# A change to a kernel

A Trainium2 kernel in raw Bass. Each change is traced through the code before it is run; then its result is given, and at the end why.

## The inputs

From the reference program:

~~~python
kernel_name = 'mk_gnn_ffn_d2_gnn_r16_2277e5'
~~~

The reference program's inputs, by name, type and shape:

~~~text
x: float32 [3125, 256]
src: int32 [100000]
dst: int32 [100000]
L0_gnn_W1: float32 [256, 256]
L0_gnn_a_src1: float32 [8, 32]
L0_gnn_a_dst1: float32 [8, 32]
L0_gnn_b1: float32 [256]
L0_gnn_W2: float32 [256, 256]
L0_gnn_a_src2: float32 [1, 256]
L0_gnn_a_dst2: float32 [1, 256]
L0_gnn_b2: float32 [256]
L0_ffn_gamma: float32 [256]
L0_ffn_beta: float32 [256]
L0_ffn_Wr: float32 [256, 8]
L0_ffn_br: float32 [8]
L0_ffn_W1: float32 [8, 256, 512]
L0_ffn_b1: float32 [8, 512]
L0_ffn_W2: float32 [8, 512, 256]
L0_ffn_b2: float32 [8, 256]
L1_gnn_Wq: float32 [256, 256]
L1_gnn_bq: float32 [256]
L1_gnn_Wk: float32 [256, 256]
L1_gnn_bk: float32 [256]
L1_gnn_Wv: float32 [256, 256]
L1_gnn_bv: float32 [256]
L1_gnn_Wp: float32 [256, 256]
L1_gnn_bp: float32 [256]
L1_gnn_ln_g: float32 [256]
L1_gnn_ln_b: float32 [256]
L1_gnn_W1: float32 [1024, 256]
L1_gnn_b1: float32 [1024]
L1_gnn_W2: float32 [256, 1024]
L1_gnn_b2: float32 [256]
L1_ffn_sW1: float32 [256, 256]
L1_ffn_sb1: float32 [256]
L1_ffn_sW2: float32 [256, 128]
L1_ffn_sb2: float32 [128]
L1_ffn_sW3: float32 [128, 256]
L1_ffn_sb3: float32 [256]
L1_ffn_eW1: float32 [4, 256, 128]
L1_ffn_eb1: float32 [4, 128]
L1_ffn_eW2: float32 [4, 128, 64]
L1_ffn_eb2: float32 [4, 64]
L1_ffn_eW3: float32 [4, 64, 256]
L1_ffn_eb3: float32 [4, 256]
L1_ffn_gW: float32 [256, 4]
L1_ffn_gb: float32 [4]
~~~

## The kernel

This version passes the check below. Parts that the changes do not touch are left out, as marked.

~~~python
from contextlib import ExitStack
import concourse.bass as bass
from concourse import mybir
P = 128
N = 3125
NT = -(-N // P)
NP = NT * P
LAST = N - (NT - 1) * P
F = 256
KF = F // P
HEADS = 8
E = 100000
EP = 125
EJ = E // EP
KEYS = 1024
CELLS = NP * NP
CH = 400
NCH = NP // CH
NB = NCH * NT
PAD = 16384000
STEPS = 1024
ST = 5
# ... lines 23 to 26 left out
NTC = NT // TC
# ... lines 28 to 35 left out
class Chain:
    def __init__(self, eng, sem):
        self.eng, self.sem, self.n, self.base = eng, sem, 0, 0
    def __call__(self, ins):
        ins.then_inc(self.sem, 1)
        self.n += 1
        self.eng.wait_ge(self.sem, self.base + self.n)
class Core:
    def __init__(self, nc, ctx):
        self.nc, self.ctx, self.count, self.used = nc, ctx, 0, []
    def lasting_sem(self, name):
        self.count += 1
        return self.nc.alloc_semaphore(name=f"{name}_{self.count}")
    def sem(self, name):
        self.count += 1
        self.used.append(self.nc.alloc_semaphore(name=f"{name}_{self.count}"))
        return self.used[-1]
# ... lines 53 to 61 left out
    def sb(self, ctx, name, shape, dt=F32):
        self.count += 1
        return ctx.enter_context(self.nc.sbuf_tensor(f"{name}_{self.count}", shape, dt))
    def ps(self, ctx, name, shape, dt=F32):
        self.count += 1
        return ctx.enter_context(self.nc.psum_tensor(f"{name}_{self.count}", shape, dt))
MERGES = 17
ROW_BITS = 10
SET = 16
TURN = 4
TWO = 2
BANKS = 5
BANK_MODULI = (5, 7, 8, 9)
BANK_UNITS = (2016, 1800, 945, 280)
BANK_PERIOD = 2520
# ... lines 77 to 86 stand in the diff
    H, D = HEADS, F // HEADS
    NG = -(-NT // 4)
    with ExitStack() as ctx:
        ids = core.sb(ctx, "edge_ids", [P, 2, EJ + NT], I32)
        part = core.sb(ctx, "parts", [P, 3, EJ + NT], I32)
        low = core.sb(ctx, "key_low", [P, EJ + NT])
        other = core.sb(ctx, "keys_other", [P, KEYS])
# ... lines 94 to 115 left out
        rows = core.ps(ctx, "by_row", [P, 2, 512])
        flip = core.ps(ctx, "flip", [P, 2, 512])
        proj = core.ps(ctx, "proj", [P, 2, 512])
        s_pad, s_ids, s_num, s_dve, s_sign, s_diag, s_cmp, s_cols, s_rows, s_high = (core.sem(n) for n in (
# ... lines 120 to 124 left out
        s_w, s_w2, s_wx, s_proj, s_h, s_far, s_top, s_all, s_bias, s_exp = (core.sem(n) for n in (
# ... lines 126 to 129 left out
        def compare(out, lo, hi, m):
            o = pairs(out[:, :], m)
            nc.vector.tensor_tensor(o[:, :, 0, :], lo, hi, ALU.min).then_inc(s_cmp, 1)
            nc.vector.tensor_tensor(o[:, :, 1, :], lo, hi, ALU.max).then_inc(s_cmp, 1)
        def tiles_of(n):
            return range(4 * n, min(4 * n + 4, NT))
        with nc.Block() as block:
            @block.sync
            def _(sp):
# ... lines 139 to 141 left out
                sp.wait_ge(s_pad, 2)
                for r, e in enumerate((a["src"], a["dst"])):
                    sp.dma_start(ids[0:EP, r, 0:EJ], e.rearrange("(p j) -> p j", p=EP)).then_inc(s_ids, 16)
                sp.wait_ge(s_xpad, 1)
                for c in range(NTC):
                    first, whole = c * TC, TC if c < NTC - 1 else TC - 1
                    sp.dma_start(X[:, first:first + whole, :],
                                 a["x"][first * P:(first + whole) * P, :].rearrange("(t p) f -> p t f", p=P)).then_inc(s_x[c], 16)
                sp.dma_start(X[0:LAST, NT - 1, :], a["x"][(NT - 1) * P:N, :]).then_inc(s_x[NTC - 1], 16)
                sp.dma_start(g2.wx[:, :, 0:F], a["L0_gnn_W2"].rearrange("(k p) n -> p k n", p=P)).then_inc(s_w2, 16)
# ... lines 152 to 159 left out
            def _(pool):
                nc.gpsimd.iota(row[:, 0:1], pattern=[[0, 1]], base=0, channel_multiplier=1).then_inc(s_num, 1)
                for r in range(2):
                    nc.gpsimd.iota(ids[:, r, EJ:EJ + NT], pattern=[[1, NT]], base=0, channel_multiplier=NT).then_inc(s_num, 1)
                nc.gpsimd.memset(ident[:, :], 0.0).then_inc(s_id, 1)
                nc.gpsimd.memset(g.beyond, 0.0)
                pool.wait_ge(s_id, 1)
                nc.gpsimd.affine_select(out=ident[:, :], in_=ident[:, :], compare_op=ALU.not_equal, fill=1.0,
                                        base=0, pattern=[[-1, P]], channel_multiplier=1).then_inc(s_id, 1)
                nc.gpsimd.memset(pad[:, :], 0.0).then_inc(s_far, 1)
                pool.wait_ge(s_far, 1)
                nc.gpsimd.affine_select(out=pad[:, :], in_=pad[:, :], compare_op=ALU.is_ge, fill=-1e30, base=N - 1,
                                        pattern=[[-P, NT]], channel_multiplier=-1).then_inc(s_far, 1)
# ... lines 173 to 178 stand in the diff
            @block.scalar
            def _(act):
                def normalize(n):
                    for t in tiles_of(n):
                        nc.scalar.activation(normed[:, t % 8, :], X[:, t, :], ACT.Identity, scale=std[:, t:t + 1], bias=shift[:, t:t + 1]
                                             ).then_inc(s_norm, 1)
                def turn(n):
                    m = len(tiles_of(n)) * P
                    for k in range(KF):
                        act.wait_ge(s_flip, KF * n + k + 1)
                        nc.scalar.copy(XT[:, k, 4 * n * P:4 * n * P + m], flip[:, k, 0:m]).then_inc(s_turn, 1)
                def take_h(n):
                    for t in tiles_of(n):
                        act.wait_ge(s_proj, t + 1)
                        nc.scalar.copy(h[:, t, :], proj[:, t % 2, 0:F + H]).then_inc(s_h, 1)
# ... lines 194 to 208 left out
                for q in range(TURNS):
# ... lines 210 to 214 left out
                    nc.scalar.copy(high[:, :], rows[:, 1, :]).then_inc(s_high, 1)
# ... lines 216 to 222 left out
            def _(pe):
                def turn(n):
# ... lines 225 to 273 left out
            def _(dve):
# ... lines 275 to 279 left out
                def greatest():
                    dve.wait_ge(s_h, NT)
                    dve.wait_ge(s_far, 2)
# ... lines 283 to 295 left out
                def messages(i):
                    dve.wait_ge(s_exp, 2 * H)
                    two = slice(2 * i, 2 * i + 2)
                    nc.vector.tensor_tensor(g.msg[:, :, two, 0:D], h[:, :, 2 * i * D:(2 * i + 2) * D].rearrange("p t (h d) -> p t h d", h=2),
                                            av[:, :, two].unsqueeze(3).to_broadcast([P, NT, 2, D]), ALU.mult)
                    link(nc.vector.tensor_copy(g.msg[:, :, two, D], av[:, :, two]))
                def before_columns(q):
# ... lines 303 to 306 left out
                    elif q < 2 + H // 2:
                        messages(q - 2)
                def before_rows(q):
                    if q == 0:
# ... lines 311 to 318 stand in the diff
                link(nc.vector.tensor_scalar(row[:, 1:2], row[:, 0:1], 1, None, ALU.logical_shift_right))
                link(nc.vector.tensor_tensor(row[:, 2:3], row[:, 0:1], row[:, 1:2], ALU.bitwise_xor))
                for q in range(TURNS):
                    nc.vector.tensor_scalar(bit[:, q:q + 1], row[:, 2:3], q, 1, ALU.logical_shift_right, ALU.bitwise_and)
# ... lines 323 to 325 left out
                times_a(0, g.wx, g.wx[:, :, F:F + H], H)
                times_a(1, g.wx, wd[:, :, :], H)
                nc.vector.tensor_copy(g.wdb[:, :, :, :], wd[:, :, :].unsqueeze(3).to_broadcast([P, KF, H, P])).then_inc(s_wx, 1)
                dve.wait_ge(s_ids, 32)
                link(nc.vector.tensor_scalar(part[:, 0, :], ids[:, 1, :], 2622, None, ALU.mult))
                link(nc.vector.tensor_scalar(part[:, 1, :], part[:, 0, :], 20, None, ALU.logical_shift_right))
# ... lines 332 to 340 stand in the diff
                        dve.wait_ge(s_x[t // TC], 16 if t < NT - TC else 32)
                    nc.vector.bn_stats(out=stats[:, t, :], in_=X[:, t, :]).then_inc(s_stats, 1)
                for t in range(NT):
                    dve.wait_ge(s_stats, t + 1)
# ... lines 345 to 348 left out
                link(nc.vector.tensor_scalar(other[:, :], other[:, :], sign[:, TURNS:TURNS + 1], None, ALU.mult))
# ... lines 350 to 354 left out
                for k in range(1, MERGES + 1):
                    q = k - ROW_BITS - 1
                    for j in range(q, -1, -1):
                        b, out, m = (keys, other, 1 << j) if n % 2 else (other, keys, 1 << j)
                        if j == q:
                            before_columns(q)
                            for half in range(2):
                                dve.wait_ge(s_cols, 2 * q + half + 1)
                                dve.wait_ge(s_high, 3 * q + half + 1)
                                o, lo = pairs(out[:, half * 512:(half + 1) * 512], m), pairs(cols[:, half, :], m)[:, :, 0, :]
                                hi = high[:, half * 256:(half + 1) * 256].rearrange("p (g m) -> p g m", m=m)
# ... lines 366 to 373 left out
                    for j in range(min(k, ROW_BITS) - 1, -1, -1):
                        b, out, m = (keys, other, 1 << j) if n % 2 else (other, keys, 1 << j)
                        if q >= 0 and j == ROW_BITS - 1:
# ... lines 377 to 379 left out
                            compare(out, rows[:, 0:1, :], high[:, :].unsqueeze(1), m)
                        else:
                            dve.wait_ge(s_cmp, 2 * n)
                            hi = pairs(b[:, :], m)[:, :, 1, ::-1] if j == k - 1 else pairs(b[:, :], m)[:, :, 1, :]
                            compare(out, pairs(b[:, :], m)[:, :, 0, :], hi, m)
# ... lines 385 to 391 stand in the diff
    I32, F16 = mybir.dt.int32, mybir.dt.float16
    with ExitStack() as ctx:
        count16 = core.sb(ctx, "step_number_16", [P, STEPS], F16)
        ones16 = core.sb(ctx, "ones_16", [P, P], BF16)
        lasti = core.sb(ctx, "last_key", [P, 2, G], I32)
        last = core.sb(ctx, "last_block", [P, 2, G])
        past = place[:, 4 * STEPS:8 * STEPS].bitcast(BF16).rearrange("p (g n) -> p g n", g=G)
        ended = core.sb(ctx, "tile_ends_by", [P, G, NB], BF16)
        tnow = core.sb(ctx, "tile_of_step", [P, STEPS], F16)
        pick = place[:, 0:4 * STEPS].rearrange("p (g n) -> p g n", g=4)
        block_of = core.sb(ctx, "block_of_step", [P, STEPS])
        word = core.sb(ctx, "packed", [1, STEPS // TURN])
        rel = core.sb(ctx, "key_in_block", [P, STEPS], I32)
        cut = core.sb(ctx, "cut", [P, 2, STEPS], I32)
        tps = core.ps(ctx, "tile_counts", [P, 2, 512])
        bps = core.ps(ctx, "block_counts", [P, 512])
# ... lines 408 to 413 stand in the diff
                for g in range(G):
                    pe.wait_ge(s_past, g + 1)
                    for h in range(2):
                        ins = nc.tensor.matmul(tps[:, h, 0:H], ones16[:, :], past[:, g, h * H:(h + 1) * H],
                                               start=(g == 0), stop=(g == G - 1))
                ins.then_inc(s_tps, 1)
                for g in range(G):
                    pe.wait_ge(s_ended, g + 1)
                    ins = nc.tensor.matmul(bps[:, 0:NB], ones16[:, :], ended[:, g, :], start=(g == 0), stop=(g == G - 1))
# ... lines 423 to 432 stand in the diff
                nc.vector.memset(ones16[:, :], 1.0)
                link(nc.vector.tensor_copy(lasti[:, 0, :], keys[:, P - 1::P]))
                nc.vector.tensor_copy(count16[:, :], count[:, :])
                link(nc.vector.tensor_scalar(lasti[:, 1, :], lasti[:, 0, :], 16, None, ALU.logical_shift_right))
                link(nc.vector.tensor_copy(last[:, 0, :], lasti[:, 1, :]))
                link(nc.vector.tensor_tensor(last[:, 1, :], last[:, 0, :], tile[:, :], ALU.add))
                for g in range(G):
                    nc.vector.tensor_scalar(past[:, g, :], count16[:, :], last[:, 1, g:g + 1], None, ALU.is_gt).then_inc(s_past, 1)
                for g in range(G):
                    nc.vector.tensor_scalar(ended[:, g, :], count16[:, 0:NB], last[:, 0, g:g + 1], None, ALU.is_ge
                                            ).then_inc(s_ended, 1)
                dve.wait_ge(s_tps, 1)
                link(nc.vector.tensor_copy(tnow[:, :].rearrange("p (h n) -> p h n", h=2), tps[:, :, 0:H]))
# ... lines 446 to 452 stand in the diff
                pick_tile(4)
                link(nc.vector.tensor_scalar(cut[0:1, 0, :], block_of[0:1, :], 205.0, None, ALU.mult))
                pick_tile(5)
                link(nc.vector.tensor_scalar(cut[0:1, 1, :], cut[0:1, 0, :], 10, None, ALU.logical_shift_right))
                pick_tile(6)
                link(nc.vector.scalar_tensor_tensor(out=cut[0:1, 0, :], in0=cut[0:1, 1, :], scalar=float(-BANKS),
# ... lines 459 to 461 left out
                bank, block = cut[0:1, 0, :].rearrange(four, s=TURN), block_of[0:1, :].rearrange(four, s=TURN)
                link(nc.vector.tensor_scalar(word[:, :], block[:, :, TURN - 1], 1.0, float(NB + BANKS), ALU.add, ALU.min))
                link(nc.vector.tensor_scalar(word[:, :], word[:, :], float(FREE_UNIT), float(BANK_PERIOD), ALU.mult, ALU.add))
                for s in range(TURN):
# ... lines 466 to 473 stand in the diff
                    out=rel[:, :].rearrange("p (h n) -> p h n", h=2), in0=block_of[:, :].rearrange("p (h n) -> p h n", h=2),
                    scalar=-65536.0, in1=kps[:, :, 0:H], op0=ALU.mult, op1=ALU.add))
                link(nc.vector.tensor_scalar(cut[:, 0, :], rel[:, :], 7, None, ALU.arith_shift_right))
                link(nc.vector.tensor_scalar(cut[:, 1, :], rel[:, :], P - 1, None, ALU.bitwise_and))
# ... lines 478 to 542 stand in the diff
                for b in range(BANKS):
# ... lines 544 to 581 stand in the diff
        keys = core.sb(ctx, "keys", [P, KEYS])
# ... lines 583 to 594 stand in the diff
def load_counts(core, sp, cbuf, s_c, s_used, per, start=0):
    nc, C = core.nc, core.C
    rows = C[0:CELLS, 0:1].rearrange("(l t p d) o -> l p t (d o)", t=ST, p=P, d=NP)
    def load(slot, part, cols):
        sp.dma_start(cbuf[:, slot, :, :], rows[part][:, :, cols]).then_inc(s_c[slot], 16)
    def round_of_two(i, parts):
        for m in parts:
            sp.wait_ge(s_used, i * 2 * per + (m + 1) * (per // NL) + start)
            n = m + 2
            load(n % 2, n % NL, bass.ds((2 * i + n // NL) * CH, CH))
# ... lines 605 to 609 left out
def wait_counts(eng, s_c, i, u, part):
    n = u * NL + part
    eng.wait_ge(s_c[n % 2], (i * NL + n // 2 + 1) * 16)
def stage_gat_aggregate(core, g, b, H, g2):
    nc, XT = core.nc, core.XT
    D = F // H
    Q, PARTS, CP = 2, 4, 391
# ... lines 617 to 626 left out
    rows = core.C[0:CELLS, 0:1].rearrange("(t p d) o -> t p (d o)", p=P, d=NP)
    with ExitStack() as ctx:
# ... lines 629 to 638 left out
        acc = core.ps(ctx, "acc", [P, PARTS, 512])
# ... lines 640 to 662 left out
        def message(t, j):
            first = (t * H + j) * g.step
# ... lines 665 to 667 left out
        def make_row(r, n):
            q, part = divmod(n, PARTS)
            first = columns(r) + part * CP
# ... lines 671 to 682 left out
        def copy_sums(act, r):
# ... lines 684 to 686 left out
            for half in range(2):
                act.wait_ge(s_used, ((r + 1) * NT - 1) * USED_T + half + 1)
                nc.scalar.copy(sums[:, 2 * half:2 * half + 2, :], acc[:, 2 * half:2 * half + 2, 0:CP]).then_inc(s_free, 1)
        def spread_out(queue, r, raw, stacked, spread_in, raw_before):
            queue.wait_ge(s_free, 2 * r + 2)
# ... lines 692 to 730 left out
        def add_elu(dve, r):
            first = columns(r)
# ... lines 733 to 754 left out
        def read_h(act, t):
            act.wait_ge(s_proj, t + 1)
            nc.scalar.copy(g2.msg[:, t, :], slot(t)).then_inc(s_h, 1)
# ... lines 758 to 760 left out
        def last_elu(dve):
# ... lines 762 to 765 left out
            for i in range(2):
                part = last_piece(i)
                nc.vector.tensor_tensor(y[:, part], y[:, part], den[:, part], ALU.mult).then_inc(s_div, 1)
            for i in range(2):
                part = last_piece(i)
                out = XT[:, last_k, columns(LAST_R) + part.start:columns(LAST_R) + part.stop]
                dve.wait_ge(s_div, GROUPS + i)
                nc.vector.tensor_scalar(out, y[:, part], bcol[:, last_k:last_k + 1], 0.0, ALU.add, ALU.max).then_inc(s_last, 1)
                dve.wait_ge(s_last, 2 * i + 1)
                dve.wait_ge(s_elu, 3 * (GROUPS - 1) + 2 * i + 2)
                nc.vector.scalar_tensor_tensor(out=out, in0=ey[:, part], scalar=-1.0, in1=out, op0=ALU.add, op1=ALU.add).then_inc(s_last, 1)
        def last_exp(act, i):
            part = last_piece(i)
            before = 3 * (GROUPS - 1) + 2 * i
            act.wait_ge(s_div, GROUPS + i)
            nc.scalar.activation(ey[:, part], y[:, part], ACT.Relu, bias=nbcol[:, last_k:last_k + 1], scale=-1.0).then_inc(s_elu, 1)
            act.wait_ge(s_elu, before + 1)
            nc.scalar.activation(ey[:, part], ey[:, part], ACT.Exp, scale=-1.0).then_inc(s_elu, 1)
        with nc.Block() as block:
            @block.sync
            def _(sp):
                sp.dma_start(bcol[:, :], b.rearrange("(k p) -> p k", p=P), allow_slow_non_contiguous=True).then_inc(s_b, 16)
                for T in range(ROUNDS * NT):
                    r, t = divmod(T, NT)
                    if T >= CR:
                        sp.wait_ge(s_w, (T - CR + 1) * W_T)
                    sp.dma_start(cbuf[:, T % CR, :], rows[t][:, columns(r):columns(r) + CW]).then_inc(s_c[T % CR], 16)
                spread_out(sp, LAST_R, l_raw, l_stack, l_spread, 0)
                bring_home(sp, LAST_R, l_home, l_wide, 0)
            @block.tensor
            def _(pe):
# ... lines 797 to 800 left out
                for r in range(ROUNDS):
                    for t in range(NT):
# ... lines 803 to 809 left out
                        for half in range(2):
                            if t == 0 and r:
                                pe.wait_ge(s_free, 2 * (r - 1) + half + 1)
# ... lines 813 to 852 left out
            def _(pool):
                for r in range(LAST_R):
                    spread_out(pool, r, s_raw, s_stack, s_spread, r * Q * 16)
                    bring_home(pool, r, s_home, s_wide, r * 16)
# ... lines 857 to 897 left out
class GatOneHead:
    def __init__(self, core, ctx):
        self.wx = core.sb(ctx, "wx", [P, KF, F + 1])
        self.wdb = core.sb(ctx, "w_dst_columns", [P, KF, 1, P])
        place = core.sb(ctx, "weights_then_messages", [P, 24 * CH])
        self.place = place
        self.msg = place[:, 0:NT * (F + 1)].rearrange("p (t f) -> p t f", f=F + 1)
        self.elu = place[:, NT * (F + 1):NT * (F + 1) + 2 * TC * F].rearrange("p (s t f) -> p s t f", s=2, f=F)
class Routing:
    def __init__(self, core, ctx, a):
        self.gb = core.sb(ctx, "gamma_beta", [P, 2, KF])
        self.place = core.sb(ctx, "logits_values_ids", [P, 3 * NT * 8])
        self.logits, self.vals, ids = (self.place[:, i * NT * 8:(i + 1) * NT * 8].rearrange("p (t e) -> p t e", e=8) for i in range(3))
        self.ids = ids.bitcast(U32)
        self.wq = self.place[:, 0:KF * F].rearrange("p (k f) -> p k f", f=F)
        self.bq = self.place[:, KF * F:KF * F + KF]
        self.num = core.sb(ctx, "numbers", [P, P])
# ... lines 915 to 917 left out
        self.before = core.sb(ctx, "lower_ones", [P, P], BF16)
        self.every = core.sb(ctx, "ones_16", [P, P], BF16)
        self.rows = core.nc.dram_tensor("normed_rows", (NP, F), F32, kind="Internal").ap()
def stage_gat_one_head(core, g, b, a, route):
# ... lines 922 to 927 left out
    gb, L, vals, ids = route.gb, route.logits, route.vals, route.ids
    with ExitStack() as ctx:
# ... lines 930 to 947 left out
        s_const, s_const16 = core.sem("numbers_made"), core.sem("numbers_16_made")
        wr = core.sb(ctx, "w_router", [P, KF, NE])
        brb = core.sb(ctx, "b_router", [P, NE])
        acc = core.ps(ctx, "acc", [P, TC, 512])
# ... lines 952 to 954 left out
        (s_b, s_rt, s_row, s_exp, s_rho, s_w, s_used, s_inv, s_raw, s_relu, s_ey, s_elu, s_x, s_stats, s_mean, s_var, s_std, s_scale,
         s_norm, s_flip, s_xt, s_lg, s_logit, s_top, s_index, s_store, s_first, s_pad, s_es, s_all, s_bias, s_av, s_msg) = (core.sem(n) for n in (
# ... lines 957 to 1026 left out
        def read_sums(dve, i):
            dve.wait_ge(s_used, (i + 1) * NT)
            nc.vector.reciprocal(inv[:, :], acc[:, :, F]).then_inc(s_inv, 1)
# ... lines 1030 to 1066 left out
        def add_bias(dve, i):
            dve.wait_ge(s_lg, i + 1)
            nc.vector.tensor_tensor(L[:, i * TC:(i + 1) * TC, :], flip[:, 0:TC * NE].rearrange("p (t e) -> p t e", e=NE),
                                    brb[:, :].unsqueeze(1).to_broadcast([P, TC, NE]), ALU.add).then_inc(s_logit, 1)
# ... lines 1071 to 1074 left out
        def index(dve, i):
            for t in range(i * TC, (i + 1) * TC):
                dve.wait_ge(s_top, t + 1)
                nc.vector.max_index(ids[:, t, :], vals[:, t, :], L[:, t, :]).then_inc(s_index, 1)
        def find_greatest(dve):
            dve.wait_ge(s_pad, 2)
# ... lines 1081 to 1084 left out
            nc.vector.tensor_tensor(es[:, :], msg[:, :, F], most[:, :].to_broadcast([P, NT]), ALU.min).then_inc(s_bias, 1)
# ... lines 1086 to 1089 left out
        def make_messages(dve, n):
            m = msg[:, n * ST:(n + 1) * ST, 0:F]
            nc.vector.tensor_tensor(m, m, av[:, n * ST:(n + 1) * ST].unsqueeze(2).to_broadcast([P, ST, F]), ALU.mult).then_inc(s_msg, 1)
        with nc.Block() as block:
            @block.gpsimd
            def _(pool):
                nc.gpsimd.memset(pad[:, :], 0.0).then_inc(s_pad, 1)
                pool.wait_ge(s_pad, 1)
                nc.gpsimd.affine_select(out=pad[:, :], in_=pad[:, :], compare_op=ALU.is_ge, fill=-1e30, base=N - 1,
                                        pattern=[[-P, NT]], channel_multiplier=-1).then_inc(s_pad, 1)
                pool.wait_ge(s_es, 2)
                nc.gpsimd.partition_all_reduce(most[:, :], top_es[:, :], P, RMAX).then_inc(s_all, 1)
                nc.gpsimd.iota(route.num[:, :], pattern=[[1, P]], base=0, channel_multiplier=0,
                               allow_small_or_imprecise_dtypes=True).then_inc(s_const, 1)
                for j in range(2):
                    nc.gpsimd.iota(parts[:, j, :], pattern=[[1, NT]], base=TILES + j * NT, channel_multiplier=0,
                                   allow_small_or_imprecise_dtypes=True).then_inc(s_const, 1)
                nc.gpsimd.iota(parts[:, 2, :], pattern=[[0, NT]], base=0, channel_multiplier=1,
                               allow_small_or_imprecise_dtypes=True).then_inc(s_const, 1)
                nc.gpsimd.iota(route.spare[:, :], pattern=[[P, TILES]], base=0, channel_multiplier=1,
                               allow_small_or_imprecise_dtypes=True).then_inc(s_const, 1)
                pool.wait_ge(s_const16, 1)
                nc.gpsimd.affine_select(out=route.before[:, :], in_=route.every[:, :], compare_op=ALU.is_ge, fill=0.0, base=-1,
                                        pattern=[[1, P]], channel_multiplier=-1).then_inc(s_const, 1)
            @block.sync
            def _(sp):
                rows = core.C[0:CELLS, 0:1].rearrange("(l t p d) o -> l p t (d o)", t=ST, p=P, d=NP)
                sp.dma_start(cbuf[:, 0, 0, :], rows[0][:, 0, 0:TN]).then_inc(s_first, 16)
                sp.dma_start(cbuf[:, 0, 1:ST, :], rows[0][:, 1:ST, 0:TN]).then_inc(s_c[0], 16)
                for n in range(1, NL):
                    sp.dma_start(cbuf[:, n, :, :], rows[n][:, :, 0:TN]).then_inc(s_c[n], 16)
# ... lines 1121 to 1136 left out
            def _(pe):
# ... lines 1138 to 1159 left out
                done = (NTC - 1) * TC
# ... lines 1161 to 1168 left out
            def _(act):
                act.wait_ge(s_bias, 3)
                nc.scalar.activation(av[:, :], es[:, :], ACT.Exp, bias=bias[:, 0:1], scale=0.2).then_inc(s_av, 1)
                nc.scalar.activation(kap[:, :], es[:, :], ACT.Exp, bias=bias[:, 1:2], scale=0.8).then_inc(s_av, 1)
                make_rho(act, 0)
                for i in range(NTC):
                    if i:
                        elu_exp(act, i - 1)
                        root(act, i - 1)
                        turn_rows(act, i - 1)
                    if i + 1 < NTC:
                        make_rho(act, i + 1)
                elu_exp(act, NTC - 1)
                root(act, NTC - 1)
                turn_rows(act, NTC - 1)
            @block.vector
            def _(dve):
# ... lines 1186 to 1215 left out
                last = NTC - 1
# ... lines 1217 to 1225 left out
TILES = (2 * NP + 8 * (P - 1)) // P
EXPERT_STEP = 1024
EXPERT_OF_TILE = "made on the chip from eight counts of routed nodes, 0 to 7 times the step"
# ... lines 1229 to 1232 left out
def stage_experts(core, a, arena, route, parked):
    nc, XT, X, ident, C = core.nc, core.XT, core.X, core.ident, core.C
    W1, b1, W2, b2 = a["L0_ffn_W1"], a["L0_ffn_b1"], a["L0_ffn_W2"], a["L0_ffn_b2"]
    NE, _, HID = W1.shape
# ... lines 1237 to 1242 left out
    place = XT[:, :, :].rearrange("p k n -> p (k n)")
    XG_AT = 5 * HID + YR * F
    prep = arena[:, KF * NP:KF * NP + NT * 4 * 96]
    HOT_AT = S2 * TILES // 2
    RANK_AT = HOT_AT + S2 * NE
# ... lines 1248 to 1254 left out
    rows_in, gb, L, vals, ids = route.rows, route.gb, route.logits, route.vals, route.ids
    rows_out = nc.dram_tensor("expert_rows", (SPARE + 2 * NP, F), F32, kind="Internal").ap()
    diag = bass.AP(C.tensor, 0, [[NP + 1, NP], [1, 1]]).rearrange("(p t) o -> p t o", p=P)
    with ExitStack() as ctx:
# ... lines 1259 to 1275 left out
        hot = prep[:, HOT_AT:RANK_AT].rearrange("p (j t e) -> p j t e", j=2, e=NE)
        both = core.sb(ctx, "chosen_either", [P, NT + 1, NE], BF16)
        before, every, num, num16, parts, spare = route.before, route.every, route.num, route.num16, route.parts16, route.spare
        many = core.sb(ctx, "tiles_i", [P, 3, NE], I32)
        first = core.sb(ctx, "first_row", [P, 2, 5 + NE])
# ... lines 1281 to 1290 left out
        lo = XT[:, 0, 0:S2 * P // 2].bitcast(BF16).rearrange("p (s n) -> p s n", n=P)
        hi = prep[:, 0:HOT_AT].bitcast(BF16).rearrange("p (s n) -> p s n", n=TILES)
        named = XT[:, 1, 0:S2 * TILES].bitcast(BF16).rearrange("p (s u n) -> p s u n", u=2, n=TILES)
        part = core.sb(ctx, "node_part", [P, 4, TILES])
# ... lines 1295 to 1371 left out
            def _(pool):
                pool.wait_ge(s_node, 1)
                def gather(j):
                    nc.gpsimd.indirect_dma_start(out=xg[:, j % GX, :], out_offset=None, in_=rows_in[:, :],
                                                 in_offset=bass.IndirectOffsetOnAxis(node[:, j:j + 1], 0)).then_inc(s_g[j % GX], 16)
                for j in range(GX):
                    gather(j)
                nc.gpsimd.memset(msg[:, :, :, HD:2 * HD], 1.0).then_inc(s_one, 1)
                pool.wait_ge(s_node, 2)
                for j in range(TILES):
                    pool.wait_ge(s_y, j + 1)
                    nc.gpsimd.indirect_dma_start(out=rows_out[:, :], out_offset=bass.IndirectOffsetOnAxis(home[:, j:j + 1], 0),
                                                 in_=yb[:, j % YR, :], in_offset=None).then_inc(s_st[j % YR], 16)
                    if j + GX < TILES:
                        pool.wait_ge(s_flip, j + 1)
                        gather(j + GX)
                for u in range(YR):
                    pool.wait_ge(s_st[u], (TILES - u + YR - 1) // YR * 16)
# ... lines 1390 to 1692 left out
def stage_attention(core, a, kT, msg, tw, route):
    nc, XT = core.nc, core.XT
    D, Q = 32, 4
# ... lines 1696 to 1702 left out
    PARTS = 64
    SPREAD = Q * CA // PARTS
    IN_X = Q * 2 * CA
    rows = core.C[0:CELLS, 0:1].rearrange("(t p d) o -> t p (d o)", p=P, d=NP)
# ... lines 1707 to 1722 left out
        sums, den, num = rest[:, 0:2, :], rest[:, 2, :], rest[:, 3, :]
# ... lines 1724 to 1728 left out
        acc = core.ps(ctx, "acc", [P, 2, 512])
        sc = core.ps(ctx, "scores", [P, SR, 2, 512])
        s_c = [core.sem("counts_in") for _ in range(CR)]
        s_ten, s_sc, s_read, s_ex, s_cl, s_w, s_used, s_free, s_low, s_inv, s_y = (core.sem(n) for n in (
            "clip_set", "pairs_made", "pairs_read", "bounded_exps_made", "exps_bounded", "w_made", "w_used",
            "acc_read", "sums_bounded", "inverted", "y_done"))
# ... lines 1735 to 1846 left out
            def _(sp):
                for U in range(UNITS):
                    r, t = divmod(U, NT)
                    if U >= CR:
                        sp.wait_ge(s_w, (U - CR) // 2 + 1)
                    sp.dma_start(counts(U)[:, 0, :], rows[t][:, columns(r)]).then_inc(s_c[U % CR], 16)
                    if U == CR - 1:
                        tw.load(nc, sp, a)
                last_spread_out(sp)
                last_home(sp)
            @block.tensor
            def _(pe):
                project(pe, 0)
                for U in range(UNITS + LAG):
                    if U < UNITS:
                        r, t = divmod(U, NT)
                        score(pe, U)
                        if 0 < U < LAG:
                            nc.tensor.matmul(acc[:, 0, 0:CA], kT[:, 0, 0:P], XT[:, 0, 0:CA], start=True, stop=True)
                        if t == PROJECT_AT and r + 1 < ROUNDS:
                            project(pe, r + 1)
                    if U >= LAG:
                        aggregate(pe, U - LAG)
# ... lines 1870 to 1895 left out
            def _(pool):
                for r in range(ROUNDS - 1):
                    spread_out(pool, r)
                    bring_home(pool, r)
# ... lines 1900 to 1947 left out
        self.sem = core.lasting_sem("tail_weights_in")
        self.count = 0
# ... lines 1950 to 1982 left out
def stage_tail(core, a, tw, parked, out, arena):
# ... lines 1984 to 1990 left out
    PARTS = {("s", 1): KF}
# ... lines 1992 to 2017 left out
    with ExitStack() as ctx:
# ... lines 2019 to 2032 left out
        L = core.sb(ctx, "logits", [P, TC, EL])
        vals = core.sb(ctx, "vals", [P, TC, 8])
        ids = core.sb(ctx, "ids", [P, TC, 8], U32)
        idf = core.sb(ctx, "ids_f", [P, TC, 2])
        iota = core.sb(ctx, "iota", [P, NE])
        pair = core.sb(ctx, "pair", [P, TC, 2])
        hot = core.sb(ctx, "hot", [P, 2, TC, NE])
# ... lines 2040 to 2309 left out
            def _(pool):
                nc.gpsimd.iota(iota[:, :], pattern=[[1, NE]], base=0, channel_multiplier=0,
                               allow_small_or_imprecise_dtypes=True).then_inc(s_iota, 1)
            @block.sync
            def _(sp):
                sp.dma_start(e3_b[:, :, :].rearrange("p e f -> p (e f)"), a["L1_ffn_eb3"].rearrange("e f -> (e f)").partition_broadcast(P)
                             ).then_inc(s_eb_in, 16)
                for c in range(NTC):
                    if c >= SLOTS:
                        sp.wait_ge(s_feat, c - SLOTS + 1)
                    sp.dma_start(feat[:, c % SLOTS, :, :], parked[0][:, chunk(c), :]).then_inc(s_t[c % SLOTS], 16)
                    sp.dma_start(X[:, chunk(c), :], parked[1][:, chunk(c), :]).then_inc(s_x[c], 16)
                stored = 0
                for c in range(NTC):
                    sp.wait_ge(s_read, down_no[(NE - 1, c, TC - 1)] + 1)
                    whole = TC if c < LAST_C else TC - 1
                    first = c * TC
                    sp.dma_start(out[first * P:(first + whole) * P, :].rearrange("(t p) f -> p t f", p=P),
                                 X[:, first:first + whole, :]).then_inc(s_out, 16)
                    stored += 16
                sp.dma_start(out[(NT - 1) * P:N, :], X[0:LAST, NT - 1, :]).then_inc(s_out, 16)
                sp.wait_ge(s_out, stored + 16)
# ... lines 2332 to 2483 left out
        core = Core(nc, ctx)
        core.X = core.sb(ctx, "x", [P, NT, F])
        core.XT = core.sb(ctx, "xt", [P, KF, NP])
        core.ident = core.sb(ctx, "identity", [P, P])
        core.C = nc.dram_tensor("edge_counts", (CELLS, 1), F32, kind="Internal").ap()
# ... lines 2489 to 2516 left out
~~~

## The check

Each version is built for the chip and then run in the instruction-level simulator with its race detector on. The run must end, and the outputs must be finite and agree with the reference within bounds. A version can fail by a data race, a semaphore race, a deadlock, NaN or inf, wrong values, a read of memory that it has not written, or a refusal by the build. The simulator fills memory that was never written with NaN and refuses most reads of bytes that still belong to an earlier tile. The race detector takes semaphore waits and drains, with what follows from them, as order. Queue order serves between TensorE's matmuls and transposes, except in the row-tile case below; on another engine it does not order a compute instruction's write after an earlier compute instruction's read, whatever the distance. It also counts as data races, when nothing orders them, two engines on one PSUM bank and 32-partition quadrant, reads included; two matmuls from different row tiles of one tiling mode into one bank and quadrant; and two Pool instructions in which different Q7 cores both read or both write the same 16 partitions, the cores being counted from each operand's start partition. A wait on an engine's compute instruction covers its earlier compute instructions. Most reads of SBUF or PSUM bytes last written under another tensor's name are refused, padding included.

## Change 1, to the kernel above

~~~diff
--- before.py
+++ after.py
@@ -77,10 +77,14 @@
 FREE_UNIT, FREE_SHIFT, FREE_MASK = 13 * BANK_PERIOD, 15, 255
 SETS = 4
 IN_TABLE = "made on the chip from 807 tiles and 200 blocks, never negative"
-GROUP = 5
+GROUP = 4
+ROWS_TURN = 5
+BLOCKS = ROWS_TURN * NCH
+REAL_SETS = -(-(807 + NB - 1) // SET)
+PICKED = P + NB
 def merged(k):
     return k * (k + 1) // 2
-def stage_front(core, a, g, g2, keys, count, tile):
+def stage_front(core, a, g, g2, keys, count, tile, num):
     nc, ident, X, XT = core.nc, core.ident, core.X, core.XT
     I32 = mybir.dt.int32
     TURNS = MERGES - ROW_BITS
@@ -173,6 +177,8 @@
                 nc.gpsimd.iota(count[:, :], pattern=[[1, STEPS]], base=0, channel_multiplier=0,
                                allow_small_or_imprecise_dtypes=True).then_inc(s_far, 1)
                 nc.gpsimd.iota(tile[:, :], pattern=[[1, KEYS // P]], base=0, channel_multiplier=KEYS // P,
+                               allow_small_or_imprecise_dtypes=True).then_inc(s_far, 1)
+                nc.gpsimd.iota(num[:, :], pattern=[[1, CH]], base=0, channel_multiplier=0,
                                allow_small_or_imprecise_dtypes=True).then_inc(s_far, 1)
                 pool.wait_ge(s_top, 1)
                 nc.gpsimd.partition_all_reduce(allm[:, :], top[:, :], P, RMAX).then_inc(s_all, 1)
@@ -311,8 +317,8 @@
                         second_src()
                     elif q == 1:
                         second_dst()
-                nc.vector.memset(ids[:, 0, 0:EJ], 0).then_inc(s_pad, 1)
-                nc.vector.memset(ids[:, 1, 0:EJ], 4000).then_inc(s_pad, 1)
+                nc.vector.memset(ids[:, 0, 0:EJ], 4000).then_inc(s_pad, 1)
+                nc.vector.memset(ids[:, 1, 0:EJ], 0).then_inc(s_pad, 1)
                 nc.vector.memset(X[:, NT - 1, :], 0.0).then_inc(s_xpad, 1)
                 nc.vector.memset(other[:, EJ + NT:KEYS], float(PAD))
                 dve.wait_ge(s_num, 3)
@@ -332,9 +338,9 @@
                 link(nc.vector.tensor_scalar(part[:, 2, :], ids[:, 0, :], 7, None, ALU.logical_shift_right))
                 link(nc.vector.scalar_tensor_tensor(out=low[:, :], in0=ids[:, 1, :], scalar=float(P), in1=ids[:, 0, :],
                                                     op0=ALU.mult, op1=ALU.add))
-                link(nc.vector.scalar_tensor_tensor(out=low[:, :], in0=part[:, 2, :], scalar=float(65536 - P), in1=low[:, :],
+                link(nc.vector.scalar_tensor_tensor(out=low[:, :], in0=part[:, 2, :], scalar=float(NCH * 65536 - P), in1=low[:, :],
                                                     op0=ALU.mult, op1=ALU.add))
-                link(nc.vector.scalar_tensor_tensor(out=other[:, 0:EJ + NT], in0=part[:, 1, :], scalar=float(NT * 65536 - CH * P),
+                link(nc.vector.scalar_tensor_tensor(out=other[:, 0:EJ + NT], in0=part[:, 1, :], scalar=float(65536 - CH * P),
                                                     in1=low[:, :], op0=ALU.mult, op1=ALU.add))
                 for t in range(NT):
                     if t % TC == 0:
@@ -385,7 +391,7 @@
                         n += 1
                 dve.wait_ge(s_cmp, 2 * n)
     core.stage_ends()
-def stage_steps(core, keys, count, tile, d_of, s_of, at_step, at_block, place):
+def stage_steps(core, keys, count, tile, num, num4, num2, d_of, s_of, at_step, at_block, place):
     nc = core.nc
     G = KEYS // P
     H = STEPS // 2
@@ -408,6 +414,8 @@
         kps = core.ps(ctx, "step_keys", [P, 2, 512])
         s_dve, s_past, s_ended, s_tps, s_bps, s_pick, s_kps = (core.sem(n) for n in (
             "dve", "past_made", "ended_made", "tiles_counted", "blocks_counted", "picks_made", "keys_picked"))
+        def steps_of(g):
+            return (0, STEPS) if g == 0 else (g * P, min(g * P + PICKED, STEPS))
         with nc.Block() as block:
             @block.tensor
             def _(pe):
@@ -423,10 +431,17 @@
                 ins.then_inc(s_bps, 1)
                 for g in range(G):
                     pe.wait_ge(s_pick, g + 1)
+                    first, last = steps_of(g)
                     for h in range(2):
-                        ins = nc.tensor.matmul(kps[:, h, 0:H], keys[:, g * P:(g + 1) * P], pick[:, g % 4, h * H:(h + 1) * H],
-                                               start=(g == 0), stop=(g == G - 1))
+                        lo, hi = max(first, h * H), min(last, (h + 1) * H)
+                        if lo < hi:
+                            ins = nc.tensor.matmul(kps[:, h, lo - h * H:hi - h * H], keys[:, g * P:(g + 1) * P], pick[:, g % 4, lo:hi],
+                                                   start=(g == 0), stop=(g == G - 1), skip_group_check=True)
                     ins.then_inc(s_kps, 1)
+            @block.scalar
+            def _(act):
+                nc.scalar.copy(num4[:, :, :], num[:, 0:P].unsqueeze(2).to_broadcast([P, P, TURN]))
+                nc.scalar.copy(num2[:, :, :], num[:, :].unsqueeze(2).to_broadcast([P, CH, TWO]))
             @block.vector
             def _(dve):
                 link = Chain(dve, s_dve)
@@ -446,7 +461,8 @@
                 def pick_tile(g):
                     if g >= 4:
                         dve.wait_ge(s_kps, g - 3)
-                    nc.vector.tensor_scalar(pick[:, g % 4, :], tnow[:, :], tile[:, g:g + 1], None, ALU.is_equal).then_inc(s_pick, 1)
+                    of_g = slice(*steps_of(g))
+                    nc.vector.tensor_scalar(pick[:, g % 4, of_g], tnow[:, of_g], tile[:, g:g + 1], None, ALU.is_equal).then_inc(s_pick, 1)
                 for g in range(4):
                     pick_tile(g)
                 link(nc.vector.tensor_tensor(block_of[:, :], count[:, :], tnow[:, :], ALU.subtract))
@@ -466,8 +482,8 @@
                     link(nc.vector.scalar_tensor_tensor(out=at_step[:, :] if s == TURN - 1 else word[:, :], in0=bank[:, :, s],
                                                         scalar=float(BANK_UNITS[s]), in1=word[:, :], op0=ALU.mult, op1=ALU.add))
                 dve.wait_ge(s_bps, 1)
-                nc.vector.scalar_tensor_tensor(out=at_block[:, :, 0:NT], in0=bps[0:1, 0:NB].rearrange("p (c t) -> p c t", t=NT),
-                                               scalar=float(2 * SET + 1), in1=count[0:1, 0:NB].rearrange("p (c t) -> p c t", t=NT),
+                nc.vector.scalar_tensor_tensor(out=at_block[:, :, :], in0=bps[0:1, 0:NB].rearrange("p (i b) -> p i b", b=BLOCKS),
+                                               scalar=float(2 * SET + 1), in1=count[0:1, 0:NB].rearrange("p (i b) -> p i b", b=BLOCKS),
                                                op0=ALU.add, op1=ALU.add)
                 dve.wait_ge(s_kps, G)
                 link(nc.vector.scalar_tensor_tensor(
@@ -478,65 +494,55 @@
                 link(nc.vector.tensor_scalar(d_of[:, :], cut[:, 0, :], 2000.0, -1.0, ALU.min, ALU.max))
                 link(nc.vector.tensor_copy(s_of[:, :], cut[:, 1, :]))
     core.stage_ends()
-def stage_counts(core, d_of, s_of, at_step, at_block, place):
+def stage_counts(core, num4, num2, d_of, s_of, at_step, at_block, place):
     nc, C = core.nc, core.C
     F16, G = mybir.dt.float16, SET // TURN
-    PER = NT // GROUP
-    rows = C[0:CELLS, 0:1].rearrange("(l t p d) o -> l p t (d o)", t=GROUP, p=P, d=NP)
+    PER = BLOCKS // GROUP // 2
+    WIDTH = GROUP * CH
+    rows = C[0:CELLS, 0:1].rearrange("(t p d) o -> p t (d o)", p=P, d=NP)
     with ExitStack() as ctx:
-        num = core.sb(ctx, "column_number", [P, CH])
-        num4 = core.sb(ctx, "src_number_fourfold", [P, P, TURN], F16)
-        num2 = core.sb(ctx, "dst_number_twofold", [P, CH, TWO], F16)
         hot_d = place[:, 0:SET * CH].bitcast(BF16).rearrange("p (u g c s) -> p u g c s", u=2, c=CH, s=TWO)
         hot_s = place[:, SET * CH:SET * (CH + P)].bitcast(BF16).rearrange("p (u g c s) -> p u g c s", u=2, c=P, s=TURN)
         zero = core.sb(ctx, "zero", [P, CH])
         zero16 = core.sb(ctx, "zero_16", [P, CH], BF16)
-        out = core.sb(ctx, "counts_out", [P, 2, GROUP, CH])
+        out = core.sb(ctx, "counts_out", [P, 2, WIDTH])
         acc = core.ps(ctx, "acc", [P, 8, 512])
         flat = acc[:, :, :].rearrange("p b n -> p (b n)")
-        s_num, s_zero, s_hs, s_hd, s_step, s_free, s_copy, s_clr = (core.sem(n) for n in (
-            "numbers_made", "zero_made", "src_hot", "dst_hot", "step_added", "bank_free", "block_copied", "dve"))
+        s_zero, s_hs, s_hd, s_step, s_free, s_copy = (core.sem(n) for n in (
+            "zero_made", "src_hot", "dst_hot", "step_added", "bank_free", "block_copied"))
         s_out = [core.sem("group_stored") for _ in range(2)]
         with nc.Block() as block:
-            @block.gpsimd
-            def _(pool):
-                nc.gpsimd.iota(num[:, :], pattern=[[1, CH]], base=0, channel_multiplier=0,
-                               allow_small_or_imprecise_dtypes=True).then_inc(s_num, 1)
             @block.sync
             def _(sp):
                 for u in range(2):
                     nc.sync.sem_inc(s_out[u], 16)
-                def store(c, l, u, n):
-                    sp.wait_ge(s_copy, n)
-                    sp.dma_start(rows[l][:, :, bass.ds(c * CH, CH)], out[:, u, :, :]).then_inc(s_out[u], 16)
-                with sp.Fori(0, NCH // 2) as i:
+                with sp.Fori(0, NT // ROWS_TURN) as i:
                     for m in range(2 * PER):
-                        store(2 * i + m // PER, m % PER, m % 2, i * (2 * NT) + (m + 1) * GROUP)
+                        sp.wait_ge(s_copy, i * BLOCKS + (m + 1) * GROUP)
+                        sp.dma_start(rows[:, bass.ds(i * ROWS_TURN + m // 2, 1), m % 2 * WIDTH:(m % 2 + 1) * WIDTH],
+                                     out[:, m % 2:m % 2 + 1, :]).then_inc(s_out[m % 2], 16)
                 for u in range(2):
                     sp.wait_ge(s_out[u], NB // GROUP // 2 * 16 + 16)
             @block.scalar
             def _(act):
-                def steps_until(c, t):
+                def steps_until(i, b):
                     _, v = nc.values_load_multi_w_load_instructions(
-                        at_block[0:1, bass.ds(c, 1), t:t + 1], engines=[mybir.EngineType.Activation], min_val=1, max_val=STEPS + 2 * SET,
+                        at_block[0:1, bass.ds(i, 1), b:b + 1], engines=[mybir.EngineType.Activation], min_val=1, max_val=STEPS + 2 * SET,
                         skip_runtime_bounds_check_because=IN_TABLE)
                     return v[0]
                 act.wait_ge(s_zero, 1)
-                with act.Fori(0, NCH // 2) as i:
-                    for v in range(2):
-                        c = 2 * i + v
-                        done = steps_until(c, 0)
-                        for t in range(NT):
-                            m = v * PER + t // GROUP
-                            b = v * NT + t
-                            if t % GROUP == 0:
-                                act.wait_ge(s_out[m % 2], i * (PER * 16) + (m // 2 + 1) * 16)
-                            act.wait_ge(s_step, done)
-                            nc.scalar.copy(out[:, m % 2, t % GROUP, :], acc[:, t % BANKS, 0:CH]).then_inc(s_copy, 1)
-                            if t + 1 < NT:
-                                done = steps_until(c, t + 1)
-                            act.wait_ge(s_copy, i * (2 * NT) + b + 1)
-                            nc.scalar.copy(acc[:, t % BANKS, 0:CH], zero[:, :]).then_inc(s_free, 1)
+                with act.Fori(0, NT // ROWS_TURN) as i:
+                    done = steps_until(i, 0)
+                    for b in range(BLOCKS):
+                        m, j = divmod(b, GROUP)
+                        if j == 0:
+                            act.wait_ge(s_out[m % 2], i * (PER * 16) + (m // 2 + 1) * 16)
+                        act.wait_ge(s_step, done)
+                        nc.scalar.copy(out[:, m % 2, j * CH:(j + 1) * CH], acc[:, b % BANKS, 0:CH]).then_inc(s_copy, 1)
+                        if b + 1 < BLOCKS:
+                            done = steps_until(i, b + 1)
+                        act.wait_ge(s_copy, i * BLOCKS + b + 1)
+                        nc.scalar.copy(acc[:, b % BANKS, 0:CH], zero[:, :]).then_inc(s_free, 1)
             @block.tensor
             def _(pe):
                 pe.wait_ge(s_zero, 2)
@@ -544,38 +550,40 @@
                     ins = nc.tensor.matmul(acc[:, b, 0:CH], zero16[:, 0:P], zero16[:, :], start=True, stop=True)
                 ins.then_inc(s_free, BANKS)
                 nc.tensor.sem_inc(s_step, 2 * SET)
-                with pe.Fori(0, STEPS // SET // SETS) as i:
+                def add_set(n, u):
+                    _, word = nc.values_load_multi_w_load_instructions(
+                        at_step[0:1, bass.ds(n * G, G)], engines=[mybir.EngineType.PE], min_val=0, max_val=(1 << 23) - 1,
+                        skip_runtime_bounds_check_because=IN_TABLE)
+                    pe.wait_ge(s_hs, n + 1)
+                    pe.wait_ge(s_hd, n + 1)
+                    for m in range(SET):
+                        g, s = m // TURN, m % TURN
+                        if s == 0:
+                            pe.wait_ge(s_free, (word[g] >> FREE_SHIFT) & FREE_MASK)
+                        bank = nc.s_assert_within(word[g] % BANK_MODULI[s], 0, BANKS - 1, skip_runtime_bounds_check_because=IN_TABLE)
+                        nc.tensor.matmul(acc[:, bass.ds(bank, 1), 0:CH], hot_s[:, u, g, :, s], hot_d[:, u, m // TWO, :, m % TWO],
+                                         start=False, stop=False, skip_group_check=True).then_inc(s_step, 1)
+                with pe.Fori(0, REAL_SETS // SETS) as i:
                     for u in range(SETS):
-                        n = SETS * i + u
-                        _, word = nc.values_load_multi_w_load_instructions(
-                            at_step[0:1, bass.ds(n * G, G)], engines=[mybir.EngineType.PE], min_val=0, max_val=(1 << 23) - 1,
-                            skip_runtime_bounds_check_because=IN_TABLE)
-                        pe.wait_ge(s_hs, n + 1)
-                        pe.wait_ge(s_hd, n + 1)
-                        for m in range(SET):
-                            g, s = m // TURN, m % TURN
-                            if s == 0:
-                                pe.wait_ge(s_free, (word[g] >> FREE_SHIFT) & FREE_MASK)
-                            bank = nc.s_assert_within(word[g] % BANK_MODULI[s], 0, BANKS - 1, skip_runtime_bounds_check_because=IN_TABLE)
-                            nc.tensor.matmul(acc[:, bass.ds(bank, 1), 0:CH], hot_s[:, u % 2, g, :, s], hot_d[:, u % 2, m // TWO, :, m % TWO],
-                                             start=False, stop=False, skip_group_check=True).then_inc(s_step, 1)
+                        add_set(SETS * i + u, u % 2)
+                for n in range(REAL_SETS // SETS * SETS, REAL_SETS):
+                    add_set(n, n % 2)
             @block.vector
             def _(dve):
                 nc.vector.memset(zero[:, :], 0.0).then_inc(s_zero, 1)
                 nc.vector.memset(zero16[:, :], 0.0).then_inc(s_zero, 1)
-                dve.wait_ge(s_num, 1)
-                nc.vector.tensor_copy(num4[:, :, :], num[:, 0:P].unsqueeze(2).to_broadcast([P, P, TURN])).then_inc(s_clr, 1)
-                nc.vector.tensor_copy(num2[:, :, :], num[:, :].unsqueeze(2).to_broadcast([P, CH, TWO])).then_inc(s_clr, 1)
-                dve.wait_ge(s_clr, 2)
-                with dve.Fori(0, STEPS // SET // 2) as i:
+                def make_hot(n, u):
+                    dve.wait_ge(s_step, n * SET + SET)
+                    for hot, of, each, width, turn, made in ((hot_s, s_of, num4, P, TURN, s_hs), (hot_d, d_of, num2, CH, TWO, s_hd)):
+                        value = of[:, bass.ds(n * SET, SET)].rearrange("p (g s) -> p g s", s=turn).unsqueeze(2)
+                        shape = [P, SET // turn, width, turn]
+                        nc.vector.tensor_tensor(hot[:, u, :, :, :], each[:, :, :].unsqueeze(1).to_broadcast(shape),
+                                                value.to_broadcast(shape), ALU.is_equal).then_inc(made, 1)
+                with dve.Fori(0, REAL_SETS // 2) as i:
                     for u in range(2):
-                        n = 2 * i + u
-                        dve.wait_ge(s_step, n * SET + SET)
-                        for hot, of, each, width, turn, made in ((hot_s, s_of, num4, P, TURN, s_hs), (hot_d, d_of, num2, CH, TWO, s_hd)):
-                            value = of[:, bass.ds(n * SET, SET)].rearrange("p (g s) -> p g s", s=turn).unsqueeze(2)
-                            shape = [P, SET // turn, width, turn]
-                            nc.vector.tensor_tensor(hot[:, u, :, :, :], each[:, :, :].unsqueeze(1).to_broadcast(shape),
-                                                    value.to_broadcast(shape), ALU.is_equal).then_inc(made, 1)
+                        make_hot(2 * i + u, u)
+                for n in range(REAL_SETS // 2 * 2, REAL_SETS):
+                    make_hot(n, n % 2)
     core.stage_ends()
 def stage_edges(core, a, g, g2):
     with ExitStack() as ctx:
@@ -583,12 +591,15 @@
         d_of = core.sb(ctx, "dst_of", [P, STEPS], mybir.dt.float16)
         s_of = core.sb(ctx, "src_of", [P, STEPS], mybir.dt.float16)
         at_step = core.sb(ctx, "block_at_step", [1, STEPS // TURN], mybir.dt.int32)
-        at_block = core.sb(ctx, "steps_at_block", [1, NCH, 32], mybir.dt.uint16)
+        at_block = core.sb(ctx, "steps_at_block", [1, NT // ROWS_TURN, BLOCKS], mybir.dt.uint16)
+        num = core.sb(ctx, "column_number", [P, CH])
+        num4 = core.sb(ctx, "src_number_fourfold", [P, P, TURN], mybir.dt.float16)
+        num2 = core.sb(ctx, "dst_number_twofold", [P, CH, TWO], mybir.dt.float16)
         count = core.sb(ctx, "step_number", [P, STEPS])
         tile = core.sb(ctx, "tile_number", [P, KEYS // P])
-        stage_front(core, a, g, g2, keys, count, tile)
-        stage_steps(core, keys, count, tile, d_of, s_of, at_step, at_block, g2.place)
-        stage_counts(core, d_of, s_of, at_step, at_block, g2.place)
+        stage_front(core, a, g, g2, keys, count, tile, num)
+        stage_steps(core, keys, count, tile, num, num4, num2, d_of, s_of, at_step, at_block, g2.place)
+        stage_counts(core, num4, num2, d_of, s_of, at_step, at_block, g2.place)
 BIAS_A = 30.0
 BIAS_K = 35.0
 RHO_MAX = 1.5860134523134308e15
~~~

### Trace

1. The hunks in order:
   - Constants: GROUP goes 5 to 4, and ROWS_TURN=5, BLOCKS=40, REAL_SETS=ceil(1006/16)=63 and PICKED=328 are new.
   - `stage_front`: a fifth Pool iota fills `num` and increments `s_far`.
   - The pad memsets swap: src pads become 4000 and dst pads 0.
   - The key factors swap, so the block number becomes src tile * 8 + dst chunk.
   - `stage_steps`: `steps_of(g)` limits both the picks and the `kps` matmuls, and ScalarE makes `num4` and `num2`.
   - `at_block` becomes [1,5,40].
   - `stage_counts`: new store shape, `out` [P,2,1600], loops over five row turns, 63 sets with remainders, and no Pool block.
   - `stage_edges`: `num`, `num4` and `num2` move to the outer context.

2. Keys. `low` = dst*128+src, plus tile*(524288-128); `other` is `low` plus chunk*(65536-51200). This gives block*65536 + local dst*128 + local src. The largest real block is 24*8+7=199. A pad edge has tile 31 and dst 0, so block 248 and key 16252928+32, below 2^24 and below PAD=16384000. All values are exact in fp32, and pads sort after real keys.

3. Does the new iota disturb waits on `s_far`? The increments in Pool order are pad 1, pad 2, count, tile, num. The printed wait `dve.wait_ge(s_far, 2)` meets the same two pad instructions as before. `num` is written in the front stage and read by ScalarE in the next, under the same tensor name, so the old wait on `s_num` is replaced by the stage end.

4. `num4` and `num2` are fp16 integers up to 399, which are exact. They are SBUF to SBUF copies on ScalarE, which is legal. They are read in `stage_counts`, a later stage. The added space is about 4 KiB per partition in the front stage, and the total there cannot be formed from what is printed.

5. Counts stage, ScalarE and sync. Per trip there are 40 blocks in 10 groups. Group m goes to source tile 5i+m//2, columns (m%2)*1600, shape [P,1,1600] on both sides. The wait on `s_copy` is i*40+(m+1)*4. The `s_out` wait for m=9 is i*80+80, with five stores per slot per trip and 16 to start. The last wait is 200//4//2*16+16=416=25*16+16. The bank is b%5, and 40 is a multiple of 5, so the sequence runs on across trips.

6. Counts stage, TensorE and VectorE. TensorE does 15*4=60 sets and then n=60,61,62; VectorE does 31*2=62 and then n=62 in slot 0. The parities agree. `s_step` ends at 32+63*16=1040. Block 199 asks for 806+199+33=1038, which is met. Steps 1006 and 1007 belong to blocks 200 and 201 and ask for at most 202 frees; blocks 0 to 196 can be evacuated by then. No cycle shows.

7. `steps_of` on shapes: g=0 gives (0,1024), g=1 (128,456), g=3 (384,712), split at 512, and g=7 (896,1024), only in half 1. The matmul reads exactly the slice that `pick_tile` wrote, so nothing unwritten is read. Slot g%4 is reused after `dve.wait_ge(s_kps, g - 3)`. In `kps`, g=0 has start=True over both whole banks; the Trainium skill's PSUM page says the later matmuls without the first flag add where the bit is set, so partial column ranges accumulate correctly.

8. Do these ranges hold every step of group g? Group g selects with `tile[:, g:g + 1]`, and the iota is `pattern=[[1, KEYS // P]], base=0, channel_multiplier=KEYS // P`. So tile[p,g]=8p+g: group 1 is tiles 1, 9, 17, up to 1017, spread over all steps. The range (128,456) suits a numbering of g*128+p, which the code does not use; the hunk in `stage_front` leaves that iota alone. `lasti` from `keys[:, P - 1::P]` agrees with 8p+g as well.

9. First trip by hand: tile 1 has g=1 and appears near step 1, outside (128,456). For that step g=0 picks nothing, since tile 1 is not a multiple of 8, and no other group covers it. So `kps` holds 0 there. Steps 0 to 127 receive only tiles with number divisible by 8. A middle step, 600, is in g=0, 3 and 4 only. Most keys are lost.

10. What does a lost step do? `rel` = -65536*block + 0, so its dst is -512*block, clamped to -1, matching no column; in block 0 it becomes dst 0, src 0. The step and block counts (`tps`, `bps`) do not use `kps`, so no waiting changes and the run does not hang on this account.

11. Are the results merely wrong, or not finite? The self-loops come from `ids[:, r, EJ:EJ + NT]`, p*25+t, so all 3200 nodes have one, pad nodes 3125 to 3199 included. Real keys number 103200 = 806*128+32. The pad nodes have only that one key, in block 199 with the greatest dst, so they are the last 75 real keys: nodes 3168 to 3199 lie in tile 806 and nodes 3125 to 3167 in tile 805.

12. Tile 805 is 8*100+5, so g=5, with range (640,968). Its block-199 step is 805+199=1004, outside. This follows whatever the edges are. The columns of C for nodes 3125 to 3167 are therefore entirely zero.

13. The sums of weights for those columns become zero. `nc.vector.reciprocal(inv[:, :], acc[:, :, F])` in the one-head stage reads its sums with no bound printed before it, so it takes 1/0. The first aggregation's reciprocal lines are left out, but it ends in `y * den`, where zero times an infinite reciprocal would be NaN. Pad rows feed the next layer's messages as contraction rows of tile 24, and NaN times a zero count remains NaN, so it could reach every node. The attention stage names `sums_bounded`, a bound of its own, but it comes after.

14. Ranking. No race, hang or build refusal shows in the printed lines. The pick ranges lose keys on every schedule. Real nodes get wrong counts, and the pad columns of tile 805 get a zero denominator, so inf or NaN is expected before a finite comparison could be made. If a left-out line bounds the sums, the result would be finite wrong values instead.

Verdict before the run: it produces NaN or inf (chance of passing: 3 in 100).

### Result

The version produced NaN or inf.

~~~text
NonfiniteError: denominators_spread_128 has 10 nonfinite elements, 0.319693094629156%
~~~

## Trying a fix

Steps 8 to 10 found it: `steps_of` assumes tiles numbered g*128+p, the iota gives 8p+g. The 10 nonfinite `denominators_spread_128` fit columns whose keys were lost. The sort fixes the layout, so `steps_of` must span every used step, 0 to 1007; renumbering `tile` would contradict `keys`.

~~~diff
--- before.py
+++ after.py
@@ -82,5 +82,4 @@
 BLOCKS = ROWS_TURN * NCH
 REAL_SETS = -(-(807 + NB - 1) // SET)
-PICKED = P + NB
 def merged(k):
     return k * (k + 1) // 2
@@ -416,5 +415,5 @@
             "dve", "past_made", "ended_made", "tiles_counted", "blocks_counted", "picks_made", "keys_picked"))
         def steps_of(g):
-            return (0, STEPS) if g == 0 else (g * P, min(g * P + PICKED, STEPS))
+            return (0, STEPS if g == 0 else REAL_SETS * SET)
         with nc.Block() as block:
             @block.tensor
~~~

Every group now picks over all 1008 steps that the 63 sets use, so each real key reaches `kps` once. Steps 1008 to 1023 are still written by group 0 with the start flag, stay finite and feed no set. Picks and matmuls keep one shared slice, so no unwritten read arises. The remaining risk is a second fault in left-out lines that the lost keys hid; the printed store, key and wait arithmetic agrees. Chance of passing: 88 in 100.

The patched version passed the check.

The pass confirms that ranges holding all 1008 used steps cure the fault. Nearly all the narrowing is given up: groups 1 to 7 skip only steps 1008 to 1023. The forecast's "each real key reaches `kps` once" is false: 807 tiles make 1006 steps, so a tile that spans blocks has its keys picked at several steps. The first cause's "The sort fixes the layout" leans partly on left-out lines. The patched version was not run on a chip.

## Why change 1 failed

The rule comes from the code: a group's range must contain every step of its tiles that the sets use. Steps 1008 to 1023, which the patch leaves out for groups 1 to 7, feed no set. The slice `keys[:, g * P:(g + 1) * P]` and the iota of `tile` decide which tiles those are, and they lie spread over all steps. Before the change each group picked and multiplied over all `STEPS`, so the numbering of the tiles could not lose a key. The first aggregation's reciprocal line and the column order of the message are not printed, so which destinations it counts is open. A chip would lose the same counts; not run.

The trace in hindsight. The forecast was right. Step 8 decided it by working out tile[p,g]=8p+g against the ranges; steps 9 and 12 hold on recounting: 103200 = 806\*128+32; tile 805 is 8\*100+5, its range ends at 968 and its step is 1004; step 600 lies only in groups 0, 3 and 4.

Step 13 rested on left-out lines for the first aggregation's reciprocal; the message shows that denominators go nonfinite, and its element count, taken apart below, fits that stage. Its spread of NaN to later layers stays open, since the run stopped earlier. Ten elements at 0.319693% make 3128 = 2\*4\*391. If these are two heads over 1564 destinations each, and two such ranges cover the nodes, they end at 3128 and hold only 3125 to 3127 of the pad nodes named in step 12, six elements at most. The ten then likely point to real nodes as well. The patched version passed, so the check found no second fault hidden behind this one.

To carry over. When a change narrows each group's work to an index range, compute which indices the group holds from the iota and the slice that define it, at the first, a middle and the last group. An item that is used and falls outside is lost; follow it to the values it feeds, and to any sum that is later inverted.
